# A change to a kernel

A Trainium2 kernel in raw Bass. Each change is traced through the code before it is run; then its result is given, and at the end why.

## The inputs

From the reference program:

~~~python
kernel_name = 'mk_adaln_d1_jaxref_r4_9b2dc8'
~~~

The reference program's inputs, by name, type and shape:

~~~text
L0_attn_x: float32 [4, 512, 512]
L0_attn_ln1_g: float32 [512]
L0_attn_ln1_b: float32 [512]
L0_attn_ln2_g: float32 [512]
L0_attn_ln2_b: float32 [512]
L0_attn_tm_decay: float32 [512]
L0_attn_tm_first: float32 [512]
L0_attn_tm_mk: float32 [1, 1, 512]
L0_attn_tm_mv: float32 [1, 1, 512]
L0_attn_tm_mr: float32 [1, 1, 512]
L0_attn_Wk: float32 [512, 512]
L0_attn_Wv: float32 [512, 512]
L0_attn_Wr: float32 [512, 512]
L0_attn_Wo: float32 [512, 512]
L0_attn_cm_mk: float32 [1, 1, 512]
L0_attn_cm_mr: float32 [1, 1, 512]
L0_attn_Wkey: float32 [2048, 512]
L0_attn_Wval: float32 [512, 2048]
L0_attn_Wcr: float32 [512, 512]
L0_ffn_Wsh_up: float32 [2, 512, 256]
L0_ffn_Wsh_down: float32 [2, 256, 512]
L0_ffn_Wrt_up: float32 [16, 512, 256]
L0_ffn_Wrt_down: float32 [16, 256, 512]
L0_ffn_W_router: float32 [512, 16]
L0_c: float32 [4, 512]
L0_wmod: float32 [512, 3072]
~~~

## The kernel

This version passes the check below. Parts that the changes do not touch are left out, as marked.

~~~python
from contextlib import ExitStack
import concourse.bass as bass
from concourse import mybir
F32 = mybir.dt.float32
F32R = mybir.dt.float32r
BF16 = mybir.dt.bfloat16
I32 = mybir.dt.int32
U16 = mybir.dt.uint16
ALU = mybir.AluOpType
ACT = mybir.ActivationFunctionType
AX = mybir.AxisListType
P = 128
H = 512
KT = H // P
NB = 4
T = 512
TT = T // P
NT = NB * TT
F = 4 * H
MF = F // P
# ... lines 21 to 24 left out
NS = NB * T * 2 // P + NE
FULL = NB * T * 2 // P
NSX = NS + 4
# ... lines 28 to 31 left out
SB = 2
# ... lines 33 to 47 left out
def adaln_block(nc, x_d, c_d, wmod_d, vecs_d, wtm_d, wcm_d, wrt_d, wex_d, out_d):
    top = ExitStack()
    with top:
        def sem(name):
            return top.enter_context(nc.semaphore(name))
        def sbuf(stack, name, shape, dt=F32):
            return stack.enter_context(nc.sbuf_tensor(name, shape, dt))
        def psum(stack, name, shape, dt=F32):
            return stack.enter_context(nc.psum_tensor(name, shape, dt))
# ... lines 57 to 61 left out
        xs_s = nc.dram_tensor("xs_s", (NSX * P, H), F32).ap()
        ys_s = nc.dram_tensor("ys_s", (NSX * P, H), F32).ap()
# ... lines 64 to 86 left out
        wmod = sbuf(overlay, "wmod", [P, 6, KT, H])
# ... lines 88 to 119 left out
        modt = sbuf(overlay, "modt", [NB, 2, H])
# ... lines 121 to 123 left out
        mm_ps = [psum(ps1, f"mm_ps{i}", [P, 512]) for i in range(4)]
# ... lines 125 to 190 left out
        base8 = sbuf(ph3, "base8", [P, SB * TT, H])
# ... lines 192 to 242 left out
        s_wmod = [sem(f"s_wmod{i}") for i in range(6)]
        s_csil = sem("s_csil")
        s_modps = sem("s_modps")
        s_modsb = sem("s_modsb")
        s_modst = sem("s_modst")
        s_stage = [sem("s_stage0"), sem("s_stage1")]
        s_whi = sem("s_whi")
        s_wlo = sem("s_wlo")
# ... lines 251 to 254 left out
        s_nm2 = sem("s_nm2")
        s_nm3 = sem("s_nm3")
        s_h0 = sem("s_h0")
# ... lines 258 to 270 left out
        s_ke = sem("s_ke")
# ... lines 272 to 287 left out
        s_dve = sem("s_dve")
# ... lines 289 to 293 left out
        s_up = sem("s_up")
        s_gelu = sem("s_gelu")
        s_midhi = sem("s_midhi")
        s_midlo = sem("s_midlo")
# ... lines 298 to 316 left out
        s_txhi = sem("s_txhi")
        s_txlo = sem("s_txlo")
# ... lines 319 to 338 left out
        s_silo = sem("s_silo")
# ... lines 340 to 361 left out
        for b in range(NB):
# ... lines 363 to 365 left out
            elif b:
# ... lines 367 to 376 left out
        used_by = {"K": s_kw, "V": s_vm, "R": s_rw, "S": s_sr, "O": s_x2}
# ... lines 378 to 382 left out
        w_of = {"K": wkv_w[:, 0], "V": wkv_w[:, 1], "R": wro_w[:, 0], "O": wro_w[:, 1], "S": wro_w[:, 2]}
        w_load_order = ["K", "V", "R", "O", "S"]
        raw_order = [("K", 0), ("V", 0)]
        for b in range(NB):
# ... lines 387 to 389 left out
            if b + 1 < NB:
                raw_order += [("K", b + 1), ("V", b + 1)]
# ... lines 392 to 411 left out
        def gathered_lower(t):
            return (s_base, 16 * (SB * TT + SOON)) if t < SOON else (s_bsl, 16 * (NT - LATE + NB + NT - SOON))
# ... lines 414 to 419 left out
        def dn_of(t):
            return dn_ps[t % 4] if t < SB * TT else dn5_ps[(t - SB * TT) % 6]
        def ex_free():
            last = (NB - 1) * MF
# ... lines 424 to 427 left out
        def cm_free():
            return [mm_count("K", NB - 1, 3), mm_count("V", NB - 1, 3), mm_count("R", NB - 1, 3),
# ... lines 430 to 457 left out
            if b:
                return xkr[:, n % 2], s_xkr[n % 2], 16 * (n // 2)
            if k < 2:
                return xkr[:, k], s_xkr[k], 16
            return raw[:, k - 2], s_h0r[k - 2], 16 * (NT // 2 + 1)
        def bank_free(eng, s, b, j):
            before = [u for u in order1[:order1.index((s, b, j))] if u[2] == j]
            if before:
                s0, b0, _ = before[-1]
                eng.wait_ge(used_by[s0], b0 * 4 + j + 1)
# ... lines 468 to 476 stand in the diff
                    if b:
                        sp.wait_ge(s_h0st[j], 16 * b)
                        sp.wait_ge(s_hn, hn_count(1, b - 1, j))
                    sp.dma_start(xb[:, j], x_d[t]).then_inc(s_x[j], 16)
            def load_bc(b):
                if b == 1:
                    sp.wait_ge(s_bc, 32)
                    sp.wait_ge(s_modst, 32)
                sp.wait_ge(s_h0, TT * b)
                sp.dma_start(ca_bc[:, :], mod_s[1, b:b + 1, :].partition_broadcast(P)).then_inc(s_bc, 16)
                sp.dma_start(sa_bc[:, :], mod_s[0, b:b + 1, :].partition_broadcast(P)).then_inc(s_bc, 16)
            def load_half(n, src):
                if n >= 2:
                    sp.wait_ge(s_whi, n - 1)
                    sp.wait_ge(s_wlo, n - 1)
                sp.dma_start(stage[:, n % 2], src).then_inc(s_stage[n % 2], 16)
# ... lines 493 to 498 stand in the diff
            sp.dma_start(wrt[:, :, :], wrt_d).then_inc(s_bc, 16)
            for i in row_order[2:]:
                sp.dma_start(wmod[:, i], wmod_d[i]).then_inc(s_wmod[i], 16)
            load_tm(2)
            load_tm(3)
            def store_h0(b, tiles=range(TT)):
                for j in tiles:
                    t = b * TT + j
                    sp.wait_ge(s_h0, t + 1)
                    sp.dma_start(h0_s[t], xb[:, j]).then_inc(s_h0st[j], 16)
# ... lines 509 to 546 left out
            sp.wait_ge(s_ke, 3)
# ... lines 548 to 626 left out
            def store_x4(t):
                sp.wait_ge(s_x4, t + 1)
                rows = out_d[t] if SB * TT <= t < LATE else x4_s[t]
# ... lines 630 to 634 left out
            def load_ht(b):
                for i in range(2):
                    sp.wait_ge(s_h5Tst[i], 32 * (b + 1))
                if b == 0:
                    sp.wait_ge(s_kk, (NB - 1) * MF + 12)
                elif b == 1:
                    sp.wait_ge(s_kvt, TT)
                elif b == 2:
                    sp.wait_ge(s_up, KT)
                else:
                    sp.wait_ge(s_dn, SB * TT)
# ... lines 646 to 653 left out
            def load_unit(u):
                sp.wait_ge(*ex_free()[u])
                sp.dma_start(ex_raw[:, u, 1], wex_d[u]).then_inc(s_wmod[u], 16)
# ... lines 657 to 721 left out
            pairs = sp.value_load(tend[0:1, NE:NE + 1], min_val=NE // 2, max_val=NS // 2)
            with sp.Fori(0, pairs) as i:
                pair(i)
            store_y(pairs * 2, 0, pairs * 2 + 1 + AHEAD)
            sp.wait_ge(s_yst[0], pairs * 16 + 32)
            sp.sem_inc(s_end, 1)
            sp.wait_ge(s_yst[1], pairs * 16 + 16)
            sp.sem_inc(s_end, 1)
            for t in [*range(SB * TT), *range(LATE, NT)]:
                sp.wait_ge(s_o4, t + 1)
                sp.dma_start(out_d[t], g1b[:, t]).then_inc(s_out, 16)
            sp.wait_ge(s_out, 16 * (NB + SB * TT + NT - LATE))
            sp.wait_ge(s_bsl, 16 * (NT - LATE + NB + NT - SOON + LATE - SB * TT))
        @block.tensor
        def _(pe):
            def modulation(i, bank):
                pe.wait_ge(s_wmod[i], 16)
                for k in range(KT):
                    mm = pe.matmul(bank[0:NB, :], cT[:, k, :], wmod[:, i, k, :], start=k == 0, stop=k == KT - 1)
                mm.then_inc(s_modps, 1)
            def first_rows(i):
                pe.wait_ge(s_wmod[i], 16)
                for k in range(KT):
                    mm = pe.matmul(raw_ps[i][:, :], cT[:, k, 0:1].to_broadcast([P, P]), wmod[:, i, k, :],
                                   start=k == 0, stop=k == KT - 1)
                mm.then_inc(s_modps, 1)
            def turn(kind, b, blocks=range(KT)):
                for k in blocks:
# ... lines 750 to 753 left out
                    for j in range(TT):
                        mm = pe.transpose(tp_ps[k % 2][:, j, :], hn[:, j, k * P:(k + 1) * P], ident[:, :])
                    mm.then_inc(s_tp, 1)
            def turn_by_tile(kind, b, blocks):
                for k in blocks:
                    if turned(kind, b, k) > 2:
                        pe.wait_ge(s_hT, turned(kind, b, k) - 2)
                for j in range(TT):
                    pe.wait_ge(s_hn, hn_count(kind, b, j))
                    for k in blocks:
                        mm = pe.transpose(tp_ps[k % 2][:, j, :], hn[:, j, k * P:(k + 1) * P], ident[:, :])
                        if j == TT - 1:
                            mm.then_inc(s_tp, 1)
            def channels_out(s, b, tiles=range(KT)):
                m_ = mix[:, mix_slot(s, b)]
                if b == 0:
                    n = 2 * (w_load_order.index(s) + 1)
                    pe.wait_ge(s_whi, n)
                    pe.wait_ge(s_wlo, n)
                for m in tiles:
                    bank_free(pe, s, b, m)
                    for k in range(KT):
# ... lines 776 to 779 left out
                        mm = mm3(pe, mm_ps[m][:, :], w, [m_[:, i, k, :] for i in range(2)],
                                 k == 0, k == KT - 1)
                    mm.then_inc(s_mm, 1)
            def tokens_out(s, b, tiles=range(TT)):
                if b == 0:
                    n = 2 * (w_load_order.index(s) + 1)
                    pe.wait_ge(s_whi, n)
                    pe.wait_ge(s_wlo, n)
                m_ = rw if s == "O" else mix[:, mix_slot(s, b)]
                for j in tiles:
                    bank_free(pe, s, b, j)
                    for k in range(KT):
                        if j == 0:
                            if s == "O":
                                pe.wait_ge(s_rwhi, b * KT + k + 1)
                                pe.wait_ge(s_rwlo, b * KT + k + 1)
                            else:
                                pe.wait_ge(s_mhi, split_count(s, b, k))
                                pe.wait_ge(s_mlo, split_count(s, b, k))
                        a = [m_[:, i, k, j * P:(j + 1) * P] for i in range(2)]
                        mm = mm3(pe, mm_ps[j][:, :], a, [w_of[s][:, i, k, :] for i in range(2)],
                                 k == 0, k == KT - 1)
                    mm.then_inc(s_mm, 1)
            pe.wait_ge(s_const, 2)
# ... lines 804 to 819 stand in the diff
                else:
                    pe.wait_ge(s_hT, turned(1, 0, KT - 1))
                    modulation(3, tp_ps[0][:, :, :].rearrange("p j c -> p (j c)"))
                channels_out("V", b, [2])
                if b:
                    turn(2, b - 1, [2, 3])
                else:
                    modulation(4, tp_ps[1][:, :, :].rearrange("p j c -> p (j c)"))
                channels_out("V", b, [3])
                channels_out("R", b)
                if b == 0:
# ... lines 831 to 845 left out
            def key(g):
                b, m = divmod(g, MF)
# ... lines 848 to 854 left out
                if b == 0 and m % KT == 0:
                    pe.wait_ge(s_whi, 10 + 2 * (u + 1))
                    pe.wait_ge(s_wlo, 10 + 2 * (u + 1))
                if g >= 2:
                    pe.wait_ge(s_silo, g - 1)
                for k in range(KT):
# ... lines 861 to 864 left out
                    mm = mm3(pe, kk_ps[g % 2][:, :], w, [xk[:, i, k, :] for i in range(2)], k == 0, k == KT - 1)
                mm.then_inc(s_kk, 1)
            def value(g):
                b, m = divmod(g, MF)
                u = 2 * (m // KT) + 1
                if b == 0 and m % KT == 0:
                    pe.wait_ge(s_whi, 10 + 2 * (u + 1))
                    pe.wait_ge(s_wlo, 10 + 2 * (u + 1))
                pe.wait_ge(s_sihi, g + 1)
                pe.wait_ge(s_silo, g + 1)
                if g == 0:
                    pe.wait_ge(s_sr, NT)
                for j in range(TT):
# ... lines 878 to 880 left out
                    mm = mm3(pe, kv_ps[j][:, :], a, [cm_unit(u)[:, i, m % KT, :] for i in range(2)],
                             m == 0, m == MF - 1)
                mm.then_inc(s_kv, 1)
            def last_values():
                pe.wait_ge(s_sihi, NB * MF)
                pe.wait_ge(s_silo, NB * MF)
                for j in range(TT):
                    for g in (NB * MF - 2, NB * MF - 1):
                        m = g % MF
                        a = [silu[:, g % NSILU, i, j * P:(j + 1) * P] for i in range(2)]
                        w = [cm_unit(2 * (m // KT) + 1)[:, i, m % KT, :] for i in range(2)]
                        mm = mm3(pe, kv_ps[j][:, :], a, w, False, m == MF - 1)
                        if j == TT - 1 and m < MF - 1:
                            mm.then_inc(s_kv, 1)
                    mm.then_inc(s_kvt, 1)
            def turn5(t):
# ... lines 897 to 899 left out
                for k in range(KT):
                    mm = pe.transpose(t5_ps[:, k, :], h5_row(t)[:, k * P:(k + 1) * P], ident[:, :])
                mm.then_inc(s_t5, 1)
            def router(t):
                pe.wait_ge(s_h5T, t + 1)
                for k in range(KT):
                    mm = pe.matmul(rt_ps[:, t, :], h5T_of(t)[:, k, :], wrt[:, k, :], start=k == 0, stop=k == KT - 1)
                mm.then_inc(s_rt, 1)
# ... lines 908 to 915 left out
            for g in range(NB * MF):
                b, m = divmod(g, MF)
# ... lines 918 to 929 left out
                if g >= 2 and m:
                    value(g - 2)
                if b:
                    if m == 4:
                        turn5(t + 1)
                    if m == 5:
                        router(t + 1)
                        turn5(t + 3)
                    if m == 6:
                        router(t + 3)
# ... lines 940 to 965 stand in the diff
                    pe.wait_ge(s_wlo, 30)
                for j in tiles:
                    t = b * TT + j
                    if 0 in parts:
                        if t == SB * TT:
                            pe.wait_ge(s_g4, pairs * 2 + 1)
                            pe.wait_ge(s_tmhi, pairs * 2 + 1)
                            pe.wait_ge(s_tmlo, pairs * 2 + 1)
                            pe.wait_ge(s_y4, pairs * 2 + 1 + AHEAD)
                        if t >= SB * TT:
                            if t >= SB * TT + 6:
                                pe.wait_ge(s_gsh, t - 5)
                        elif t >= 4:
# ... lines 979 to 981 left out
                    for k in parts:
                        if j == 0:
                            pe.wait_ge(s_midhi, b * KT + k + 1)
                            pe.wait_ge(s_midlo, b * KT + k + 1)
                        a = [mid_of(b)[:, i, k, j * P:(j + 1) * P] for i in range(2)]
                        w = [ex_w[:, 1, i, k * H:(k + 1) * H] for i in range(2)]
                        mm = mm3(pe, dn_of(t)[:, :], a, w, k == 0, k == KT - 1)
                    if KT - 1 in parts:
                        mm.then_inc(s_dn, 1)
            def table_row():
                pe.wait_ge(s_col, 1)
                for i in range(2):
                    mm = pe.matmul(tab_ps[:, i], cols[0:NSX, i:i + 1], ident[0:NSX, 0:NSX], start=True, stop=True)
                mm.then_inc(s_tabps, 1)
            last = NT - TT
            first, rest, every = range(KT - 1), [KT - 1], range(KT)
            shared_up(0, [0, 1])
            turn5(last)
            shared_up(0, [2])
            router(last)
            turn5(last + 1)
            shared_up(0, [3])
            router(last + 1)
            turn5(last + 2)
            shared_down(0, [0], [0, 1])
            router(last + 2)
            turn5(last + 3)
            shared_down(0, [0], [2, 3])
            router(last + 3)
            shared_down(0, [1], every)
            shared_down(0, [2], [0, 1])
# ... lines 1013 to 1021 stand in the diff
            def turn_x(par, xs_count):
                pe.wait_ge(s_xs[par], xs_count)
                for k in range(KT):
                    mm = pe.transpose(xs_ps[par][:, k, :], xsb[:, par, k * P:(k + 1) * P], ident[:, :])
                mm.then_inc(s_tx, 1)
            def word_of(q):
                return nc.values_load(tab[0:1, 0, bass.ds(q, 1)], engines=[mybir.EngineType.PE], min_val=0,
                                      max_val=8 * NE - 1,
                                      skip_runtime_bounds_check_because="a word is 9 e + BASE - ERING (e // ERING), e under NE")
            def slot_of(word):
                return nc.s_assert_within(
                    word & 7, 0, RING - 1, skip_runtime_bounds_check_because="the low bits are (.. mod RING)")
            def up(word, r, par, count):
                pe.wait_ge(s_exr, word)
                pe.wait_ge(s_txlo, count)
                for k in range(KT):
# ... lines 1038 to 1040 left out
                    mm = mm3(pe, up4_ps[par][:, 0:H // 2], a, w, k == 0, k == KT - 1)
                mm.then_inc(s_u4, 1)
            def turn_m(par, count):
                pe.wait_ge(s_g4, count)
                for k in range(2):
                    mm = pe.transpose(tm_ps[:, k, :], mb[:, par, k * P:(k + 1) * P], ident[:, :])
                mm.then_inc(s_tm, 1)
            def down(r, par, count, free_count):
                pe.wait_ge(s_tmlo, count)
                pe.wait_ge(s_y4, free_count)
                for k in range(2):
# ... lines 1052 to 1054 left out
                    mm = mm3(pe, dn4_ps[par][:, :], a, w, k == 0, k == 1)
                mm.then_inc(s_d4, 1)
# ... lines 1057 to 1061 left out
            pairs = pe.value_load(tend[0:1, NE:NE + 1], min_val=NE // 2, max_val=NS // 2)
# ... lines 1063 to 1065 left out
            pe.wait_ge(s_gsh, SB * TT - 2)
            up(w0, slot_of(w0), 0, 1)
            shared_down(1, [3], rest)
            pe.wait_ge(s_gsh, SB * TT - 1)
# ... lines 1070 to 1073 left out
                down(slot_of(w0), 0, i * 2 + 1, i * 2 + 1)
                w2 = word_of(i * 2 + 2)
                turn_m(1, i * 2 + 2)
                up(w2, slot_of(w2), 0, i * 2 + 3)
                turn_x(1, i * 16 + 32)
                down(slot_of(w1), 1, i * 2 + 2, i * 2 + 2)
                w3 = word_of(i * 2 + 3)
                turn_m(0, i * 2 + 3)
                return w2, w3
            with pe.Fori(0, pairs) as i:
                held = [pe.snap(kept[k], min_val=0, max_val=8 * NE - 1) for k in range(2)]
# ... lines 1085 to 1093 stand in the diff
        @block.vector
        def _(dve):
            own = Count(s_dve)
            def done(ins):
                dve.wait_ge(s_dve, own.up(ins))
            dve.memset(hT[:, :, 0:1], 0.0).then_inc(s_const, 1)
            dve.wait_ge(s_csil, 1)
            dve.tensor_tensor(cT[:, :, :], cT[:, :, :], sgc[:, :, :], ALU.mult).then_inc(s_csil, 1)
            def aggregated(st, mv, s_out, j0=0, j1=TT):
                for j in range(j0, j1):
                    ins = dve.bn_aggr(mv[:, j], st[:, j])
# ... lines 1105 to 1123 left out
            def first_norm_c(b):
# ... lines 1125 to 1129 left out
                for j in range(TT):
                    dve.scalar_tensor_tensor(out=xb[:, j], in0=xb[:, j], scalar=rs1[:, j:j + 1], in1=shift[:, :],
                                             op0=ALU.mult, op1=ALU.add).then_inc(s_h0, 1)
            def first_norm_d(b):
                if b:
                    dve.wait_ge(s_rs2, b)
                for j in range(TT):
                    dve.wait_ge(s_h0, b * TT + j + 1)
# ... lines 1138 to 1140 left out
            def centred(kind, b):
                mv, rs, nm, s_r, s_out = ((mv2, rs2, nm2, s_rs2, s_nm2) if kind == 1 else
# ... lines 1143 to 1149 left out
            def differences(kind, b, blocks=range(KT)):
                for k in blocks:
# ... lines 1152 to 1154 left out
            def mixed(s, b, k):
                vec = {"K": V_MK, "V": V_MV, "R": V_MR, "X": V_CK, "S": V_CR}[s]
# ... lines 1157 to 1175 left out
            def v_out(b, m):
                n = b * KT + m + 1
                dve.wait_ge(s_e2, n)
                dve.wait_ge(s_mm, mm_count("V", b, m))
                dve.tensor_tensor(eT[:, m, :], mm_ps[m][:, :], eT[:, m, :], ALU.mult).then_inc(s_vm, 1)
# ... lines 1181 to 1185 left out
            def r_out(b, m):
# ... lines 1187 to 1189 left out
                dve.tensor_tensor(eT[:, m, :], mm_ps[m][:, :], eT[:, m, :], ALU.mult).then_inc(s_rw, 1)
# ... lines 1191 to 1194 left out
            def o_out(b, j):
# ... lines 1196 to 1203 left out
                dve.tensor_tensor(x2b[:, j], mm_ps[j][:, :], h0r[:, t % 2], ALU.add).then_inc(s_x2, 1)
            def o_stats(b, j):
# ... lines 1206 to 1212 left out
                elif j == TT - 1:
# ... lines 1214 to 1223 left out
            def gate_floor(i):
                src = modr[:, i]
                dve.wait_ge(s_modsb, row_count(i))
                done(dve.tensor_scalar(modt[:, 0], src, 0.0, 2.0, ALU.is_ge, ALU.mult))
                done(dve.tensor_scalar(modt[:, 1], src, -1.0, 0.25, ALU.mult, ALU.max))
                done(dve.tensor_tensor(modt[:, 1], src, modt[:, 1], ALU.max))
                dve.scalar_tensor_tensor(out=src, in0=modt[:, 0], scalar=-1.0, in1=modt[:, 1],
                                         op0=ALU.add, op1=ALU.mult).then_inc(s_ke, 1)
            first_norm_a(0)
            first_norm_b(0)
            first_norm_c(0)
            first_norm_d(0)
# ... lines 1236 to 1242 stand in the diff
            differences(1, 0, [2])
            mixed_lo("K", 0, 0)
            mixed("K", 0, 2)
            differences(1, 0, [3])
            mixed_lo("K", 0, 1)
            mixed("K", 0, 3)
            mixed_lo("K", 0, 2)
            mixed("V", 0, 0)
            mixed_lo("K", 0, 3)
            for k in range(1, KT):
                mixed("V", 0, k)
                mixed_lo("V", 0, k - 1)
            mixed_lo("V", 0, 3)
            for b in range(NB):
# ... lines 1257 to 1298 left out
                    mixed("X", b - 1, 1)
                    mixed_lo("S", b - 1, 3)
                    r_out(b, 1)
                    rw_lo(b, 0)
                    mixed("X", b - 1, 2)
                    mixed("X", b - 1, 3)
                    r_out(b, 2)
                    rw_lo(b, 1)
                    r_out(b, 3)
                    rw_lo(b, 2)
                    rw_lo(b, 3)
# ... lines 1310 to 1315 stand in the diff
                    rw_lo(b, 1)
                    r_out(b, 3)
                    rw_lo(b, 2)
                    rw_lo(b, 3)
                if more:
                    differences(1, b + 1)
                    mixed("K", b + 1, 0)
                    mixed("K", b + 1, 1)
                    mixed_lo("K", b + 1, 0)
                    mixed("K", b + 1, 2)
                    mixed_lo("K", b + 1, 1)
                    mixed("K", b + 1, 3)
                    mixed_lo("K", b + 1, 2)
                    mixed("V", b + 1, 0)
                    mixed_lo("K", b + 1, 3)
                    o_out(b, 0)
                    mixed("V", b + 1, 1)
                    mixed_lo("V", b + 1, 0)
                    o_stats(b, 0)
                    o_out(b, 1)
                    mixed("V", b + 1, 2)
                    mixed_lo("V", b + 1, 1)
                    o_stats(b, 1)
                    o_out(b, 2)
                    mixed("V", b + 1, 3)
                    mixed_lo("V", b + 1, 2)
                    o_stats(b, 2)
                    mixed_lo("V", b + 1, 3)
# ... lines 1344 to 1370 left out
            def silu_lo(g):
                dve.wait_ge(s_sihi, g + 1)
                dve.tensor_tensor(silu[:, g % NSILU, 1, :], kk_ps[g % 2][:, :], silu[:, g % NSILU, 0, :].bitcast(F32),
                                  ALU.subtract).then_inc(s_silo, 1)
            def post_a(t):
                if t < NT - TT:
                    dve.wait_ge(s_kv, (t // TT + 1) * MF)
# ... lines 1378 to 1385 left out
            def post_c(t):
# ... lines 1387 to 1393 left out
                if t < TT:
                    dve.wait_ge(s_wlo, 26)
# ... lines 1396 to 1475 left out
            for g in range(NB * MF):
                b, m = divmod(g, MF)
                t = (b - 1) * TT
                if m == MF - 1 and b + 1 < NB:
                    xk_lo(b + 1, [0, 1])
                silu_lo(g)
                if m == MF - 1 and b + 1 < NB:
# ... lines 1483 to 1515 left out
            def mid_lo(n):
                b, m = divmod(n, KT)
                dve.wait_ge(s_midhi, n + 1)
                dve.tensor_tensor(mid_of(b)[:, 1, m, :], up_ps[n % 2][:, :], mid_of(b)[:, 0, m, :].bitcast(F32),
                                  ALU.subtract).then_inc(s_midlo, 1)
            def gb_shared(t):
                dve.wait_ge(s_dn, t + 1)
                dve.wait_ge(s_gb, 16 * (t // TT + 1))
                if t < TT:
                    dve.wait_ge(s_x4st[t], 16 * NB)
                if t == TT:
                    dve.wait_ge(s_rt, NT)
                    for i in range(2):
                        dve.wait_ge(s_h5Tst[i], 16 * NT // 2)
                dve.tensor_tensor(base8[:, t], dn_ps[t % 4][:, :], gb_bc[:, :], ALU.mult).then_inc(s_gsh, 1)
# ... lines 1531 to 1599 left out
            def table_d():
                dve.wait_ge(s_tabps, 1)
                dve.tensor_copy(tab[:, :, :], tab_ps[:, :, :]).then_inc(s_tab, 1)
# ... lines 1603 to 1610 left out
            mid_lo(0)
# ... lines 1612 to 1615 left out
            mid_lo(1)
            post_a(t + 3)
            post_b(t + 3)
            post_d(t + 2)
            post_c(t + 3)
            mid_lo(2)
            post_d(t + 3)
            mid_lo(3)
            ht_lo(1, [0, 1])
            route(NB - 1)
            gb_shared(0)
            ht_lo(1, [2])
            place_a(NB - 1)
            place_b(NB - 1)
# ... lines 1630 to 1649 stand in the diff
                dve.wait_ge(s_txhi, count)
                dve.tensor_tensor(xsT[:, par, 1], xs_ps[par][:, :, :], xsT[:, par, 0].bitcast(F32), ALU.subtract)\
                    .then_inc(s_txlo, 1)
            def turned_mid_lo(par, count):
                dve.wait_ge(s_tmhi, count)
                dve.tensor_tensor(mbT[:, par, 1], tm_ps[:, 0:2, :], mbT[:, par, 0].bitcast(F32), ALU.subtract)\
                    .then_inc(s_tmlo, 1)
            def y_out(par, count, stored):
                dve.wait_ge(s_d4, count)
                if stored is not None:
                    dve.wait_ge(s_yst[par], stored)
# ... lines 1661 to 1665 left out
            gb_shared(TT + 3)
            dve.wait_ge(s_gsh, SB * TT)
            dve.sem_inc(s_y4, AHEAD)
            turned_mid_lo(0, 1)
            pairs = dve.value_load(tend[0:1, NE:NE + 1], min_val=NE // 2, max_val=NS // 2)
# ... lines 1671 to 1677 left out
            with dve.Fori(0, pairs) as i:
                pair(i)
            y_out(0, pairs * 2 + 1, pairs * 16 + 16)
# ... lines 1681 to 1693 left out
            def based(t):
                if t == 0:
                    dve.wait_ge(s_base, 16 * SB * TT)
                base = base8[:, t] if t < SB * TT else bsb[:, t - LATE]
                dve.tensor_tensor(g1b[:, t], g1b[:, t], base, ALU.add).then_inc(s_o4, 1)
            def combine(tiles, middle=()):
# ... lines 1700 to 1702 left out
                for n in middle:
                    mid_lo(n)
                if tiles[0] >= SB * TT:
# ... lines 1706 to 1708 left out
                for t in tiles:
                    if t >= SB * TT:
# ... lines 1711 to 1713 left out
                    if SB * TT <= t < LATE:
# ... lines 1715 to 1722 left out
            mid_lo(8)
            mid_lo(9)
            combine([0])
            mid_lo(10)
            ht_lo(3, [0, 1])
            mid_lo(11)
# ... lines 1729 to 1732 left out
            mid_lo(12)
            combine([7])
            mid_lo(13)
            combine([8, 9], middle=[14])
            mid_lo(15)
# ... lines 1738 to 1741 left out
        def _(act):
            act.wait_ge(s_small, 16)
            act.activation(sgc[:, :, :], cT[:, :, :], ACT.Sigmoid).then_inc(s_csil, 1)
            def weight_hi(n):
                if n >= 26:
                    act.wait_ge(s_wmod[(n - 26) // 2], 32)
                    act.activation(ex_part(n, 0), ex_part(n, 1, ex_raw), ACT.Copy).then_inc(s_whi, 1)
# ... lines 1749 to 1758 left out
                act.activation(w[:, 0, k0:k0 + KT // 2, :], stage[:, n % 2].rearrange("p (k c) -> p k c", c=H),
                               ACT.Copy).then_inc(s_whi, 1)
            def hn_out(kind, b, tiles=range(TT)):
                src, rs, nm, s_nm = (xb, rs2, nm2, s_nm2) if kind == 1 else (x2b, rs3, nm3, s_nm3)
# ... lines 1763 to 1769 left out
            def to_hT(kind, b, blocks=range(KT)):
                g, o = (V_G1, V_B1) if kind == 1 else (V_G2, V_B2)
                for k in blocks:
# ... lines 1773 to 1777 left out
            def mixed_hi(s, b, tiles=range(KT)):
                i = split_order.index((s, b))
                for k in tiles:
                    act.wait_ge(s_raw, split_count(s, b, k))
                    if i >= 2 and k == 0:
                        act.wait_ge(s_mm, mm_count(*split_order[i - 2], 3))
                    act.activation(mix[:, i % 2, 0, k, :], raw_at(s, b, k), ACT.Copy)\
                        .then_inc(s_mhi, 1)
            def w_out(b, tiles):
                for m in tiles:
                    act.wait_ge(s_mm, mm_count("K", b, m))
                    if b:
                        act.wait_ge(s_rwlo, (b - 1) * KT + m + 1)
                    act.activation(eT[:, m, :], mm_ps[m][:, :], ACT.Relu, scale=-1.0,
# ... lines 1792 to 1802 left out
            def sigmoids(b, tiles):
                for m in tiles:
                    act.wait_ge(s_mm, mm_count("R", b, m))
                    act.activation(mm_ps[m][:, :], mm_ps[m][:, :], ACT.Sigmoid).then_inc(s_sig, 1)
# ... lines 1807 to 1811 left out
            def sr_out(b, tiles=range(TT)):
                for j in tiles:
# ... lines 1814 to 1817 left out
                    else:
                        act.wait_ge(s_ke, 3)
                    act.activation(srb[:, t % 2], mm_ps[j][:, :], ACT.Sigmoid).then_inc(s_sr, 1)
            def rows_out(i, bank):
                act.wait_ge(s_modps, rows_summed(i))
                if i in (1, 4):
                    ins = act.activation(modr[:, i], bank[0:NB, :], ACT.Identity, bias=1.0)
                else:
                    ins = act.activation(modr[:, i], bank[0:NB, :], ACT.Copy)
                ins.then_inc(s_modsb, 1)
            groups = [(xs_s, q) for q in range(0, NSX, 4)] + [(ys_s, q) for q in range(NSX - 4, -1, -4)]
            def clear_slots(i):
                if i == 0:
                    act.wait_ge(s_con, 1)
                rows_s, q = groups[i]
                act.dma_start(rows_s[q * P:(q + 4) * P, :].rearrange("(p r) h -> p (r h)", p=P)
                              .rearrange("p (k c) -> p k c", c=P),
                              zero[:, :].rearrange("p (k c) -> p k c", k=1).to_broadcast([P, 4 * KT, P]))\
                    .then_inc(s_zero, 16)
            act.wait_ge(s_modps, 1)
# ... lines 1838 to 1853 stand in the diff
            for b in range(NB):
                more = b + 1 < NB
                w_out(b, [0, 1])
                exps(b, [0])
                if b:
                    hn_out(2, b - 1, [0, 1])
                w_out(b, [2])
                exps(b, [1])
                if b:
                    hn_out(2, b - 1, [2, 3])
                w_out(b, [3])
                if more:
                    clear_slots(6 * b + 0)
                mixed_hi("R", b, [0, 1])
                if b == 0:
                    rows_out(3, tp_ps[0][:, :, :].rearrange("p j c -> p (j c)"))
                mixed_hi("R", b, [2])
                exps(b, [2])
                mixed_hi("R", b, [3])
                if more:
                    clear_slots(6 * b + 1)
# ... lines 1875 to 1877 left out
                if more:
                    clear_slots(6 * b + 2)
                if b == 0:
                    rows_out(4, tp_ps[1][:, :, :].rearrange("p j c -> p (j c)"))
                    weight_hi(6)
                    weight_hi(7)
                if b:
                    to_hT(2, b - 1, [2, 3])
                    mixed_hi("S", b - 1, [0, 1])
# ... lines 1887 to 1889 left out
                if b:
                    mixed_hi("S", b - 1, [2])
                if more:
                    hn_out(1, b + 1, [2, 3])
                if b:
                    mixed_hi("S", b - 1, [3])
                sigmoids(b, [1])
                if more:
                    clear_slots(6 * b + 3)
# ... lines 1899 to 1906 left out
                if more:
                    clear_slots(6 * b + 4)
# ... lines 1909 to 1914 left out
                if more:
                    mixed_hi("K", b + 1)
# ... lines 1917 to 1921 left out
                if more:
                    clear_slots(6 * b + 5)
                if more:
                    mixed_hi("V", b + 1)
# ... lines 1926 to 1934 left out
            mixed_hi("S", NB - 1, [0])
            to_hT(2, NB - 1, [2])
            mixed_hi("S", NB - 1, [1])
            to_hT(2, NB - 1, [3])
            mixed_hi("S", NB - 1, [2, 3])
            weight_hi(12)
            weight_hi(13)
            def xk_hi(b, tiles=range(KT)):
                for k in tiles:
# ... lines 1944 to 1946 left out
                    if b:
                        act.wait_ge(s_kk, b * MF)
# ... lines 1949 to 1956 left out
            def to_h5T(t):
# ... lines 1958 to 1960 left out
                elif t >= 2:
# ... lines 1962 to 1967 left out
                    act.wait_ge(s_end, 2)
                for k in tiles:
                    act.activation(ht_of(b)[:, 0, k, :], ht_of(b)[:, 1, k, :].bitcast(F32), ACT.Copy)\
                        .then_inc(s_hthi, 1)
            act.wait_ge(s_xraw, NB * KT)
            xk_hi(0)
            sr_out(NB - 1)
            for g in range(NB * MF):
                b, m = divmod(g, MF)
                if m == MF - 1 and b + 1 < NB:
                    xk_hi(b + 1, [0, 1])
# ... lines 1979 to 1986 stand in the diff
                if m == MF - 1 and b + 1 < NB:
                    xk_hi(b + 1, [2, 3])
                if b == NB - 1 and m in (9, 10, 11, 12):
                    weight_hi(26 + 2 * (m - 9))
                    weight_hi(27 + 2 * (m - 9))
                if b == NB - 1 and m == 13:
                    ht_hi(0)
                if b == NB - 1 and m == 15:
                    weight_hi(34)
                    weight_hi(35)
            def gelu(b, tiles=range(KT)):
                for m in tiles:
                    n = b * KT + m
                    act.wait_ge(s_up, n + 1)
                    act.activation(up_ps[n % 2][:, :], up_ps[n % 2][:, :], ACT.Gelu).then_inc(s_gelu, 1)
                    act.wait_ge(s_gelu, n + 1)
                    if b == 0 and m == 0:
                        act.wait_ge(s_kk, NB * MF)
                    if b == 1 and m == 0:
                        act.wait_ge(s_kvt, TT)
                    if 2 <= b < SB:
                        act.wait_ge(s_dn, (b - 1) * TT)
                    act.activation(mid_of(b)[:, 0, m, :], up_ps[n % 2][:, :], ACT.Copy).then_inc(s_midhi, 1)
            last = NT - TT
            gelu(0, [0])
            weight_hi(36)
            gelu(0, [1])
            to_h5T(last)
            weight_hi(37)
            gelu(0, [2])
            to_h5T(last + 1)
            gelu(0, [3])
            to_h5T(last + 2)
            ht_hi(1, [0, 1])
# ... lines 2021 to 2029 stand in the diff
            def gelu4(par, count):
                act.wait_ge(s_u4, count)
                act.activation(mb[:, par], up4_ps[par][:, 0:H // 2], ACT.Gelu).then_inc(s_g4, 1)
            def turned_mid_hi(par, count):
                act.wait_ge(s_tm, count)
                act.activation(mbT[:, par, 0], tm_ps[:, 0:2, :], ACT.Copy).then_inc(s_tmhi, 1)
            turned_hi(0, 1)
            turned_hi(1, 2)
            gelu4(0, 1)
            turned_mid_hi(0, 1)
            act.wait_ge(s_tab, 1)
            pairs = act.value_load(tend[0:1, NE:NE + 1], min_val=NE // 2, max_val=NS // 2)
            with act.Fori(0, pairs) as i:
# ... lines 2043 to 2053 left out
            gelu(2, [0, 1])
            scaled([0])
            ht_hi(3, [0, 1])
            gelu(2, [2])
            ht_hi(3, [2, 3])
            scaled([1])
            gelu(2, [3])
            scaled([2, 3, 4, 5, 6, 7, 8, 9])
            gelu(3, [0])
            gelu(3, [1])
            gelu(3, [2])
            scaled([10, 11])
            gelu(3, [3])
            scaled([12, 13, 14, 15])
        @block.gpsimd
        def _(pool):
# ... lines 2070 to 2093 left out
            def weight_lo(n):
                if n >= 26:
                    pool.wait_ge(s_whi, n + 1)
                    pool.tensor_tensor(ex_part(n, 1), ex_part(n, 1, ex_raw), ex_part(n, 0).bitcast(F32),
                                       ALU.subtract).then_inc(s_wlo, 1)
                    return
                w = w_of[w_load_order[n // 2]] if n < 10 else cm_unit((n - 10) // 2)
                k0 = (n % 2) * KT // 2
                pool.wait_ge(s_whi, n + 1)
                pool.tensor_tensor(w[:, 1, k0:k0 + KT // 2, :], stage[:, n % 2].rearrange("p (k c) -> p k c", c=H),
                                   w[:, 0, k0:k0 + KT // 2, :].bitcast(F32), ALU.subtract).then_inc(s_wlo, 1)
            def rsqrt(rs, mv, b, s_in, s_out, kind, j0=0, j1=TT):
                pool.wait_ge(s_in, b + 1 + (j0 > 0))
                if b and kind:
                    pool.wait_ge(s_hn, hn_count(kind, b - 1, TT - 1))
                pool.tensor_tensor(rs[:, j0:j1].rearrange("p (t a) -> p t a", a=1), mv[:, j0:j1, 1:2],
# ... lines 2110 to 2117 stand in the diff
            for b in range(NB):
                if b + 1 < NB:
                    rsqrt(rs1, mv1, b + 1, s_st1, s_rs1, 0)
                    rsqrt(rs2, mv2, b + 1, s_st2, s_rs2, 1)
                for n in {0: (6, 7, 8, 9), NB - 1: (10, 11)}.get(b, ()):
                    weight_lo(n)
                if b < NB - 1:
                    rsqrt(rs3, mv3, b, s_st3, s_rs3, 2)
            rsqrt(rs3, mv3, NB - 1, s_st3, s_rs3, 2, 0, TT - 1)
            rsqrt(rs3, mv3, NB - 1, s_st3, s_rs3, 2, TT - 1, TT)
            pool.wait_ge(s_xraw, NB * KT)
# ... lines 2129 to 2146 left out
            def post_rsqrt(t):
                pool.wait_ge(s_st5, t + 1)
                if t >= 2:
                    pool.wait_ge(s_h5, t - 1)
                pool.tensor_tensor(rs5[:, t % 2:t % 2 + 1], mv5[:, t % 2, 1:2], neghalf[:, :], ALU.pow)\
                    .then_inc(s_rs5, 1)
# ... lines 2153 to 2156 left out
            for b in range(NB):
                if b:
                    for j in range(TT):
                        post_rsqrt((b - 1) * TT + j)
# ... lines 2161 to 2169 left out
                    pool.memset(ntile[:, :, 0:1], 0.0).then_inc(s_con, 1)
                    pool.memset(used[:, 0:1], 0.0).then_inc(s_con, 1)
                    pool.memset(now[:, :], 0.0).then_inc(s_con, 1)
            def ht_lo(b, tiles=range(KT)):
                if b:
                    pool.wait_ge(s_htlo, b * KT)
                for k in tiles:
                    n = b * KT + k
                    pool.wait_ge(s_hthi, n + 1)
                    pool.tensor_tensor(ht[:, 1, k, :], ht[:, 1, k, :].bitcast(F32), ht[:, 0, k, :].bitcast(F32),
                                       ALU.subtract).then_inc(s_htlo, 1)
# ... lines 2181 to 2190 stand in the diff
            def expert_done(e):
                end = pool.value_load(tend[0:1, e:e + 1], min_val=1, max_val=NS)
                pool.wait_ge(s_d4, end)
            def raw_of(e):
                return ex_raw[:, ring_slot(e), 1] if ring_slot(e) < BASE + PRE else raw6[:, 1]
            def expert_load(e):
                if e < ERING:
                    pool.wait_ge(s_up, SB * KT)
                else:
                    expert_done(e - ERING)
                    pool.tensor_tensor(thr[:, e:e + 1], zero[:, 0:1], zero[:, 1:2], ALU.add)
# ... lines 2202 to 2215 left out
            pool.wait_ge(s_wlo, 38)
# ... lines 2217 to 2249 left out
            pool.wait_ge(s_base, 16 * SB * TT)
# ... lines 2251 to 2262 left out
            pool.wait_ge(s_up, (NB - 1) * KT + 1)
            for t in range(NG, NT):
                gather_upper(t)
            for t in range(SB * TT, LATE):
# ... lines 2267 to 2269 left out
def kernel(**inputs):
# ... lines 2271 to 2280 left out
    wmod = np.stack([tiled(g["wmod"][:, i * 512:(i + 1) * 512]).reshape(128, 4, 512) for i in range(6)])
# ... lines 2282 to 2291 left out
    ins = {"x": x, "c": c, "wmod": wmod, "vecs": vecs, "wtm": wtm, "wcm": wcm,
# ... lines 2293 to 2303 left out
~~~

## The check

Each version is built for the chip and then run in the instruction-level simulator with its race detector on. The run must end, and the outputs must be finite and agree with the reference within bounds. A version can fail by a data race, a semaphore race, a deadlock, NaN or inf, wrong values, a read of memory that it has not written, or a refusal by the build. The simulator fills memory that was never written with NaN and refuses most reads of bytes that still belong to an earlier tile.

## Change 1, to the kernel above

~~~diff
--- before.py
+++ after.py
@@ -468,9 +468,7 @@
         @block.sync
         def _(sp):
             sp.dma_start(cT[:, :, :], c_d).then_inc(s_small, 16)
-            for i in (1, 0):
-                sp.dma_start(wmod[:, i], wmod_d[i]).then_inc(s_wmod[i], 16)
-            nx = [0]
+            sp.dma_start(wmod[:, 1], wmod_d[1]).then_inc(s_wmod[1], 16)
             def load_x(b, tiles=range(TT)):
                 for j in tiles:
                     t = b * TT + j
@@ -493,6 +491,7 @@
             def load_tm(n):
                 load_half(n, wtm_d[n // 2, :, (n % 2) * HALF:(n % 2 + 1) * HALF])
             load_x(0)
+            sp.dma_start(wmod[:, 0], wmod_d[0]).then_inc(s_wmod[0], 16)
             load_tm(0)
             load_tm(1)
             sp.dma_start(vecs[:, :, :], vecs_d).then_inc(s_bc, 16)
@@ -804,16 +803,18 @@
             pe.wait_ge(s_csil, 2)
             first_rows(1)
             first_rows(0)
-            for i in range(3):
+            for i in range(2):
                 modulation(i, mm_ps[i])
-            modulation(5, mm_ps[3])
             turn_by_tile(1, 0, [0, 1])
             turn(1, 0, [2, 3])
+            modulation(2, mm_ps[2])
             for b in range(NB):
                 for m in range(KT):
                     if b == 0:
                         pe.wait_ge(s_modsb, m + 2)
                     channels_out("K", b, [m])
+                    if b == 0 and m == 0:
+                        modulation(5, mm_ps[3])
                 channels_out("V", b, [0, 1])
                 if b:
                     turn(2, b - 1, [0, 1])
@@ -940,26 +941,28 @@
                     if m == 8:
                         prefix_sums(b - 1)
             last_values()
-            def shared_up(b, tiles=range(KT)):
+            def shared_up(b, tiles=range(KT), blocks=range(KT)):
                 for m in tiles:
                     n = b * KT + m
-                    if n >= 2:
-                        pe.wait_ge(s_midlo, n - 1)
-                    else:
-                        pe.wait_ge(s_silo, NB * MF)
-                    if m == 0 and b == SB:
-                        pe.wait_ge(s_txhi, pairs * 2 + 2)
-                        pe.wait_ge(s_txlo, pairs * 2 + 2)
-                    if n == 0:
-                        pe.wait_ge(s_whi, 28)
-                        pe.wait_ge(s_wlo, 28)
-                    for k in range(KT):
+                    if 0 in blocks:
+                        if n >= 2:
+                            pe.wait_ge(s_midlo, n - 1)
+                        else:
+                            pe.wait_ge(s_silo, NB * MF)
+                        if m == 0 and b == SB:
+                            pe.wait_ge(s_txhi, pairs * 2 + 2)
+                            pe.wait_ge(s_txlo, pairs * 2 + 2)
+                        if n == 0:
+                            pe.wait_ge(s_whi, 28)
+                            pe.wait_ge(s_wlo, 28)
+                    for k in blocks:
                         if m == 0:
                             pe.wait_ge(s_hthi, b * KT + k + 1)
                             pe.wait_ge(s_htlo, b * KT + k + 1)
                         w = [ex_w[:, 0, i, k * H + m * P:k * H + (m + 1) * P] for i in range(2)]
                         mm = mm3(pe, up_ps[n % 2][:, :], w, [ht_of(b)[:, i, k, :] for i in range(2)], k == 0, k == KT - 1)
-                    mm.then_inc(s_up, 1)
+                    if KT - 1 in blocks:
+                        mm.then_inc(s_up, 1)
             def shared_down(b, tiles, parts):
                 if b == 0 and 0 in tiles:
                     pe.wait_ge(s_whi, 30)
@@ -1013,9 +1016,9 @@
             prefix_sums(NB - 1)
             shared_down(0, [2], [2, 3])
             shared_down(0, [3], every)
-            shared_up(1, [0, 1])
+            shared_up(1, [0, 1, 2])
             table_row()
-            shared_up(1, [2, 3])
+            shared_up(1, [3])
             shared_down(1, [0], every)
             shared_down(1, [1, 2], every)
             pe.wait_ge(s_tab, 1)
@@ -1085,9 +1088,11 @@
                 w2, w3 = pair(i, *held)
                 nc.reg_mov(kept[0], w2)
                 nc.reg_mov(kept[1], w3)
+            shared_up(SB, [0], range(2))
             down(slot_of(pe.snap(kept[0], min_val=0, max_val=8 * NE - 1)), 0, pairs * 2 + 1, pairs * 2 + 1)
+            shared_up(SB, [0], range(2, KT))
             for b in range(SB, NB):
-                shared_up(b)
+                shared_up(b, range(b == SB, KT))
                 shared_down(b, [0, 1], range(KT - 1))
                 shared_down(b, [0, 1], rest)
                 shared_down(b, [2, 3], every)
@@ -1236,7 +1241,6 @@
             centred(1, 0)
             dve.wait_ge(s_bc, 32)
             dve.tensor_scalar(floor[:, :], vecs[:, V_FIRST, :], -1.0, PP0, ALU.mult, ALU.add).then_inc(s_ke, 1)
-            gate_floor(2)
             differences(1, 0, [0, 1])
             mixed("K", 0, 0)
             mixed("K", 0, 1)
@@ -1310,6 +1314,7 @@
                 else:
                     r_out(b, 0)
                     r_out(b, 1)
+                    gate_floor(2)
                     gate_floor(5)
                     rw_lo(b, 0)
                     r_out(b, 2)
@@ -1630,20 +1635,20 @@
             ht_lo(1, [3])
             gates_a()
             table_a()
+            mid_lo(4)
             table_b()
             table_c()
+            mid_lo(5)
             gb_shared(1)
-            mid_lo(4)
             gb_shared(2)
-            mid_lo(5)
+            table_d()
+            mid_lo(6)
             gb_shared(3)
-            mid_lo(6)
             mid_lo(7)
-            table_d()
+            gb_shared(TT)
             gates_b()
             by_expert()
             last_tiles()
-            gb_shared(TT)
             gb_shared(TT + 1)
             gb_shared(TT + 2)
             def turned_lo(par, count):
@@ -1838,16 +1843,19 @@
             act.activation(ca_bc[:, :], raw_ps[1][:, :], ACT.Identity, bias=1.0).then_inc(s_modsb, 1)
             weight_hi(0)
             weight_hi(1)
-            for i in range(3):
+            for i in range(2):
                 rows_out(i, mm_ps[i])
             hn_out(1, 0)
-            rows_out(5, mm_ps[3])
             act.wait_ge(s_bc, 32)
             to_hT(1, 0)
-            mixed_hi("K", 0)
+            mixed_hi("K", 0, [0, 1])
+            rows_out(2, mm_ps[2])
+            mixed_hi("K", 0, [2, 3])
             weight_hi(2)
             weight_hi(3)
-            mixed_hi("V", 0)
+            mixed_hi("V", 0, [0, 1])
+            rows_out(5, mm_ps[3])
+            mixed_hi("V", 0, [2, 3])
             weight_hi(4)
             weight_hi(5)
             act.wait_ge(s_ke, 1)
@@ -1979,8 +1987,10 @@
                 silu_hi(g)
                 if 14 + g < 26:
                     weight_hi(14 + g)
-                elif 18 + g - 12 < len(groups):
+                elif g < 14:
                     clear_slots(18 + g - 12)
+                elif 17 <= g < 23:
+                    clear_slots(20 + g - 17)
                 if b and m in (4, 5):
                     to_h5T((b - 1) * TT + 2 * (m - 4))
                     to_h5T((b - 1) * TT + 2 * (m - 4) + 1)
@@ -2021,9 +2031,9 @@
             to_h5T(last + 3)
             ht_hi(1, [2, 3])
             ht_hi(2)
+            gelu(1)
             act.wait_ge(s_sub, 1)
             act.activation(pr[:, :, :], pr[:, :, :], ACT.Exp).then_inc(s_exp, 1)
-            gelu(1)
             def turned_hi(par, count):
                 act.wait_ge(s_tx, count)
                 act.activation(xsT[:, par, 0], xs_ps[par][:, :, :], ACT.Copy).then_inc(s_txhi, 1)
@@ -2110,8 +2120,10 @@
                                    neghalf[:, :].rearrange("p (t a) -> p t a", a=1).to_broadcast([P, j1 - j0, 1]),
                                    ALU.pow).then_inc(s_out, 1)
             rsqrt(rs1, mv1, 0, s_st1, s_rs1, 0)
+            pool.wait_ge(s_h0, TT)
             weight_lo(0)
             rsqrt(rs2, mv2, 0, s_st2, s_rs2, 1)
+            pool.wait_ge(s_nm2, 1)
             weight_lo(1)
             for n in range(2, 6):
                 weight_lo(n)
@@ -2181,10 +2193,10 @@
             for n in range(26, 34):
                 weight_lo(n)
             ht_lo(0)
+            for t in range(NT - TT, NT):
+                post_rsqrt(t)
             weight_lo(34)
             weight_lo(35)
-            for t in range(NT - TT, NT):
-                post_rsqrt(t)
             scatters(NB - 1)
             weight_lo(36)
             weight_lo(37)
~~~

### Trace

**1. Hunks in order.**
- a. SP: the load of `wmod[:, 0]` moves behind `load_x(0)`; `nx = [0]` is removed.
- b. PE: early `modulation` covers rows 0 and 1 only; row 2 (`mm_ps[2]`) moves after the turns; row 5 (`mm_ps[3]`) moves behind `channels_out("K", 0, [0])`. Touches `s_modps`, `s_modsb`.
- c. PE: `shared_up` gains `blocks`; touches `up_ps`, `s_up`.
- d. PE: `table_row()` comes after three tiles of `shared_up(1, ...)`.
- e. PE: tile 0 of `shared_up(SB)` is split around the last `down`.
- f. DVE: `gate_floor(2)` moves to just before `gate_floor(5)`; `s_ke` order changes.
- g. DVE: `mid_lo(4..7)`, `table_*`, `gb_shared` reordered.
- h. ACT: `rows_out(2)` and `rows_out(5)` move later, among the `mixed_hi` calls.
- i. ACT: `clear_slots` schedule changes (`s_zero`).
- j. ACT: `gelu(1)` moves before the Exp on `pr`.
- k. Pool: two new waits, `s_h0 >= TT` and `s_nm2 >= 1`.
- l. Pool: `post_rsqrt` of the last four tiles moves before `weight_lo(34)`.

**2. Hunk a.** `first_rows(0)` and `modulation(0)` still wait for `s_wmod[0] >= 16`. `load_x(0)` has no wait for b = 0, so SP reaches the moved load. No printed line uses `nx`.

**3. `s_modps` order (b).** Old: first_rows 1, first_rows 0 give 1, 2; rows 0, 1, 2, 5 give 3, 4, 5, 6; rows 3, 4 give 7, 8. New: the same sequence, with only turns and the group K0 in between, which increment `s_tp` and `s_mm`. `rows_summed` is left out and unchanged, and the order it counts is kept.

**4. `s_modsb` order (h).** The first five printed increments on ACT: `ca_bc` = 1, `rows_out(0)` = 2, `rows_out(1)` = 3, `rows_out(2)` = 4, `rows_out(5)` = 5. This agrees with `pe.wait_ge(s_modsb, m + 2)`: K tile m waits for 2, 3, 4, 5, the evacuation of `mm_ps[0..3]`. The new order gives the same numbers.

**5. PSUM `mm_ps[2]`, `mm_ps[3]` in batch 0.** `modulation(2)` is the first writer of `mm_ps[2]`; ACT reads it after `s_modps`; K tile 2 writes it after `s_modsb >= 4`. `modulation(5)` writes `mm_ps[3]` while K0 uses `mm_ps[0]`; K tile 3 waits for `s_modsb >= 5`. Each is a separate `[P, 512]` fp32 tensor, one bank. Both reuses are guarded.

**6. Can K tile 3 ever get `s_modsb >= 5`?** `rows_out(5)` now stands behind `mixed_hi("K", 0)`, `weight_hi(2)`, `weight_hi(3)` and `mixed_hi("V", 0, [0, 1])`. In `mixed_hi` the wait on `s_mm` needs `i >= 2`; `raw_order` begins K0, V0. `split_order` is left out; the passing code also runs `mixed_hi("V", 0)` here, but there all four K tiles were free to finish, so the index matters. With `mix[:, i % 2]` holding two slots, K0 and V0 are the first two users in ACT's program order, so i is 0 and 1 and no `s_mm` wait arises. The `s_raw` wait needs DVE's `mixed("V", 0, 0)` and `mixed("V", 0, 1)`. The body of `mixed` is left out. DVE reaches them after `differences`, `mixed("K")` and `mixed_lo("K")`, which hang on ACT's `to_hT` and `mixed_hi("K")`, all earlier. `weight_hi(2)` and `(3)` need stage loads, which need `s_wlo` from Pool: step 10. No printed wait on K tile 3 lies in this chain.

**7. K tile 2.** `rows_out(2)` follows `mixed_hi("K", 0, [0, 1])` and waits for `modulation(2)`, which PE issues right after `turn(1, 0, [2, 3])`. That turn needs `s_hT` from `to_hT(1, 0)`, earlier on ACT. `rows_out(5)` needs `modulation(5)`, behind K0, which needs the four K splits and `s_whi`, `s_wlo >= 2`; all precede it on ACT. K1 needs 3, already given. The chain advances.

**8. `s_ke` (f).** Old: floor = 1, gate 2 = 2, gate 5 = 3. New: the same values, value 2 later. Printed waiters ask 1 and 3. Two `gate_floor` calls now adjoin and share `modt`. The last instruction of `gate_floor(2)` reads `modt[:, 0]` and `modt[:, 1]` and increments `s_ke`, with no `done`. The next engine instruction, first of `gate_floor(5)`, writes `modt[:, 0]`; only `dve.wait_ge(s_modsb, row_count(5))` stands between, a count made by ACT that says nothing of DVE's read. Was this write after read ordered before? DVE waits on `s_ke` are not printed. In the old code many DVE instructions lay between, and a later wait on a semaphore raised by a later DVE instruction or a consumer of one covered the read. In the new code nothing lies between. The Trainium skill, page "VectorE: DVE Perf Modes", states that a same-engine read after write needs a semaphore under relaxed ordering; for a write after read it does not say. The page "PSUM — Partial Sum Buffer" gives VectorE's queue as strict FIFO. The kernel offers evidence: in `gate_floor`, `done` follows the write of `modt[:, 0]` although the next instruction is independent, and `first_norm_d` waits on its own `s_h0` for a read after write. Neither isolates a write after read. The pair has no semaphore edge: an unordered read and write of `modt[:, 0]`.

**9. Hunks c, e.** Split tile n = 8, `up_ps[0]`: blocks 0, 1 carry the waits `s_midlo >= 7`, `s_txhi`, `s_txlo >= pairs*2 + 2`; blocks 2, 3 increment `s_up` once. `range(True, 4)` gives tiles 1 to 3; `range(False, 4)` gives all. `s_up` ends at 16. The `down` in between writes `dn4_ps[0]` with a start flag; the wait on `s_tx*` suggests `up_ps` shares banks with `xs_ps`, not `dn4_ps`, and the allocation is left out. New question: `s_txlo >= pairs*2 + 2` and `s_hthi`, `s_htlo >= 9, 10` now precede the last `down`. `ht_hi(2)` runs early on ACT; the place of `ht_lo(2)` is left out. `load_ht(2)` waits only for `s_up >= KT`. DVE's loop body, which raises `s_txlo`, precedes the final `y_out`. No printed cycle.

**10. Hunk k.** `s_h0 >= 4` comes from `first_norm_c(0)`, which needs `rs1` (given) and modulation results, not `s_wlo`. `s_nm2 >= 1` comes from `centred(1, 0)` after Pool's `rsqrt(rs2)`. SP's loads of rows 2 to 5 precede `load_tm(2)`. Both waits can be met.

**11. Hunks d, g, j.** PE: up 4, 5, 6, then `table_row` (waits `s_col`). Up 6 needs `s_midlo >= 5` from `mid_lo(4)`, which needs `gelu(1, 0)`; ACT now runs it before the `s_sub` wait. `table_b`, `table_c` follow, then `mid_lo(5)`, `table_d` (needs `table_row`, reached), `mid_lo(6)`, `mid_lo(7)` (up 7 needs `s_midlo >= 6`). `gb_shared(TT)` needs `shared_down(1, [0])`, which needs `s_midlo >= 8`. The Exp follows `gelu(1)` and precedes `gates_b`'s need. Bodies of `table_a`, `table_b` and `table_c` are left out, so own-engine edges there cannot be checked.

**12. Hunks i, l.** g = 12, 13 give groups 18, 19; g = 17 to 22 give 20 to 25: 26 groups. The old code ran to `len(groups)`; 26 means NSX = 52, NE = 16, which matches slot counts plausibly but NE is left out. The last clears come later; waiters on `s_zero` are left out. `post_rsqrt(12..15)` needs `post_a`, and of the count that `weight_lo` raises PE's `shared_up(0)` needs only `s_wlo >= 28`.

**13. Weighing.** The count chains close and no printed deadlock appears. The one printed new pair with no semaphore is the write after read on `modt[:, 0]` between the adjoining `gate_floor` calls, met early in batch 0 on every schedule. Whether FIFO order on VectorE covers it is not stated. The forecast is a data race there; otherwise a pass.

Verdict before the run: it fails with a data race (chance of passing: 42 in 100).

### Result

The version failed with a data race.

~~~text
RaceCondition: Single-core race (core 0)
WRITE(modt) without proper synchronization with prior op READ(modt) which is DVE instruction #99, but this WRITE is only synchronized with DVE instructions through #98.
Prior Instruction I-5397 : DVE TensorScalarPtr wait:S[s_dve]>=43 out=[dt.float32@modr_set+1024:[[3072, 4], [1, 512]]] in=[dt.float32@modt_set:[[1024, 4], [1, 512]], -1, dt.float32@modt_set+512:[[1024, 4], [1, 512]]] op0=AluOpType.add reverse0=False op1=AluOpType.mult reverse1=False apply_transpose=False is_tensor_scalar_addr=False is_scalar_tensor_tensor=True is_tensor_tensor_scan=False negate_second_output=False  update:S[s_ke]++1
Current Instruction I-5399 : DVE TensorScalarPtr wait:S[s_modsb]>=5 out=[dt.float32@modt_set:[[1024, 4], [1, 512]]] in=[dt.float32@modr_set+2560:[[3072, 4], [1, 512]], 0, 2] op0=AluOpType.is_ge reverse0=False op1=AluOpType.mult reverse1=False apply_transpose=False is_tensor_scalar_addr=False is_scalar_tensor_tensor=False is_tensor_tensor_scan=False negate_second_output=False  update:S[s_dve]++1
~~~

## Trying a fix

Step 8 found this fault: I-5397, DVE instruction #99, ends `gate_floor(2)`, and I-5399 opens `gate_floor(5)` by writing `modt`, ordered only through #98. The repair must wait for #99's own increment, `s_ke` at 2, between the two calls.

~~~diff
--- before.py
+++ after.py
@@ -1316,4 +1316,5 @@
                     r_out(b, 1)
                     gate_floor(2)
+                    dve.wait_ge(s_ke, 2)
                     gate_floor(5)
                     rw_lo(b, 0)
~~~

The printed increments of `s_ke` are `floor`, gate 2 and gate 5, so count 2 means that the last read of `modt` is complete; gate 5 raises the count only after the wait. Both counted increments stand earlier on DVE, so the wait can end. The remaining risk is a fault that this one hid, most likely in the reordered `mid_lo`, `table_d` and `gb_shared` calls, whose neighbours are partly left out. A pass is more likely. Chance of passing: 80 in 100.

The patched version passed the check.

The run confirms that the wait on `s_ke` at 2 cures the fault in the simulator; the patched version was not run on a chip. Every hunk of the change stays. What it gives up is any overlap of the end of `gate_floor(2)` with the start of `gate_floor(5)`. The try's "must wait for #99's own increment" is too strict: a wait on a count raised by a later DVE compute instruction, or by something that follows from one, would cover the read too. A `done`-style wait inside `gate_floor` would be another place to mend. No run tested the other hunks alone, so none is proven by itself.

## Why change 1 failed

The rule comes from the message: a write after a read on VectorE needs a wait that covers the read, or an explicit drain, and VectorE's queue order is not counted.

In the passing kernel the two calls lay far apart. DVE's waits in between, such as the one on `s_mm` in `v_out`, which follows `mixed_lo` through PE, likely covered the read.

The Trainium skill, page "VectorE: DVE Perf Modes", states the hazard for a same-engine read after write; harm from this write after read on a chip is unsettled.

The trace in hindsight. Step 8 decided it. The result settles the doubt of step 13 for the check: queue order on VectorE is not accepted as cover for this write after read.

The message bears out step 4's count for `rows_out(5)`. Step 9 is false in "`load_ht(2)` waits only for `s_up >= KT`": the printed `load_ht` first waits for `s_h5Tst[0]` and `s_h5Tst[1]` to reach `32 * (b + 1)`, which is 96 for b = 2. Step 1 is false in "`s_ke` order changes": the printed increments keep their order, as step 8 counts, and only value 2 comes later. Step 7 is false in "all precede it on ACT": `s_wlo` is raised by `weight_lo` on Pool, whose new waits are the matter of step 10. None of these bears on the race.

Steps 6, 9, 11 and 12 rested in part on left-out lines (`split_order`, `ht_lo(2)`, `table_a`, `table_b`, `table_c`, NE, `s_zero` waiters); step 12's NE = 16 was a guess. The patched version keeps those hunks and passes, which clears them together and for the simulator only.

To carry over. When a reordering makes two calls of one helper adjoin on an engine and they share a scratch tensor, check that the second call's first write stands behind a wait on a semaphore increment by the first call's last read or by a later compute instruction of that engine, or behind an explicit drain; a wait on another engine's count orders them only if that count itself follows from the read.
